# A change to a kernel

A Trainium2 kernel in raw Bass. Each change is traced through the code before it is run; then its result is given, and at the end why.

## The inputs

From the reference program:

~~~python
kernel_name = 'mk_adaln_d1_jaxref_r4_17a8f1'
_drawn_inputs = setup_inputs
def setup_inputs(seed: int=0):
    np.random.seed(seed)
    _w = jnp.asarray
    def _L0_attn_setup():
        import jax, jax.numpy as jnp
        import numpy as np
        B, S, D_MODEL, D_K = (4, 512, 256, 1)
        D_QKV = D_MODEL * D_K
        MASK_NEG = -9000000000000000.0
        def _scaled_dot_product_attention(q, k, v):
            d_k = k.shape[-1]
            scores = jnp.einsum('bqd,bkd->bqk', q, k) / jnp.sqrt(jnp.float32(d_k))
            scores = jnp.triu(scores, k=0)
            scores = jnp.where(scores == 0, MASK_NEG, scores)
            attn = jax.nn.softmax(scores, axis=-1)
            return jnp.einsum('bqk,bkd->bqd', attn, v)
        key = jax.random.key(seed)
        kx, kw = jax.random.split(key)
        x = jax.random.normal(kx, (B, S, D_MODEL), dtype=jnp.float32)
        W = jax.random.normal(kw, (D_MODEL, 3 * D_QKV), dtype=jnp.float32) * (1.0 / np.sqrt(D_MODEL))
        return {'x': x, 'W': W}
    _L0_attn_in = _L0_attn_setup()
    def _L0_ffn_setup():
        import jax, jax.numpy as jnp
        import numpy as np
        TOP_K = 2
        key = jax.random.key(seed)
        k1, k2, k3, k4, k5 = jax.random.split(key, 5)
        B, S, D, F, E = (2, 256, 256, 512, 8)
        return {'x': jax.random.normal(k1, (B, S, D), dtype=jnp.float32), 'router_kernel_DE': jax.random.normal(k2, (D, E), dtype=jnp.float32) * 0.02, 'kernel_gating_EDF': jax.random.normal(k3, (E, D, F), dtype=jnp.float32) * 0.02, 'kernel_up_EDF': jax.random.normal(k4, (E, D, F), dtype=jnp.float32) * 0.02, 'kernel_down_EFD': jax.random.normal(k5, (E, F, D), dtype=jnp.float32) * 0.02}
    _L0_ffn_in = _L0_ffn_setup()
    _L0_c = _w((lambda *s: np.random.randn(*s).astype(np.float32) * 0.05)(4, 256))
    _L0_wmod = _w((lambda *s: np.random.randn(*s).astype(np.float32) * 0.05)(256, 6 * 256) * 256 ** (-0.5))
    _d = {'L0_attn_x': _L0_attn_in['x'], 'L0_attn_W': _L0_attn_in['W'], 'L0_ffn_router_kernel_DE': _L0_ffn_in['router_kernel_DE'], 'L0_ffn_kernel_gating_EDF': _L0_ffn_in['kernel_gating_EDF'], 'L0_ffn_kernel_up_EDF': _L0_ffn_in['kernel_up_EDF'], 'L0_ffn_kernel_down_EFD': _L0_ffn_in['kernel_down_EFD'], 'L0_c': _L0_c, 'L0_wmod': _L0_wmod}
    _x0 = _d['L0_attn_x']
    _d['L0_attn_x'] = jax.random.normal(jax.random.fold_in(jax.random.key(seed), 1), (4, 1024, 256), dtype=_x0.dtype)
    del _x0
    return _d
def setup_inputs(seed=0):
    import zlib
    import numpy as np
    out = dict(_drawn_inputs(seed))
    spreads = {}
    factors = {'L0_ffn_router_kernel_DE': 8.0,
     'L0_ffn_kernel_gating_EDF': 8.0,
     'L0_ffn_kernel_up_EDF': 8.0,
     'L0_ffn_kernel_down_EFD': 8.0}
    for name, (base, spread) in spreads.items():
        noise = np.random.default_rng([zlib.crc32(name.encode()), seed]).standard_normal(out[name].shape)
        drawn = base * np.exp(spread * noise) if base else spread * noise
        out[name] = jnp.asarray(drawn.astype(out[name].dtype))
    for name, factor in factors.items():
        out[name] = (out[name] * factor).astype(out[name].dtype)
    return out
~~~

## The kernel

This version passes the check below. Parts that the changes do not touch are left out, as marked.

~~~python
from contextlib import ExitStack
import concourse.bass as bass
from concourse import mybir
fp32 = mybir.dt.float32
bf16 = mybir.dt.bfloat16
i32 = mybir.dt.int32
f32r = mybir.dt.float32r
ALU = mybir.AluOpType
ACT = mybir.ActivationFunctionType
AX = mybir.AxisListType
P = 128
B, S, D = 4, 1024, 256
E, F = 8, 512
DC, FC = D // P, F // P
NT = S // P
HALF = S // 2
# ... lines 17 to 29 left out
ORDER = [0, 7, 1, 6, 2, 5, 3, 4]
# ... lines 31 to 39 left out
        self.first, self.later, self.end, self.n = first, later, end, buffers
# ... lines 41 to 57 left out
def main_uses():
    tp, misc = [], []
    for k in range(NT):
# ... lines 61 to 67 left out
        if k >= NT - OWN_H:
            tp.append(("h", k - (NT - OWN_H)))
    return tp, misc
TP_MAIN, MISC_MAIN = main_uses()
TPU = Uses([("v", 0), ("v", 1), ("v", 2), ("v", 3)] + TP_MAIN,
# ... lines 73 to 78 left out
SC_FREED = 3
def nth(batch, per_batch, k):
    return batch * per_batch + (k + 1)
def build(nc, x, attn_w, router, w_gate, w_up, w_down, cond, w_mod, out):
    ctx = ExitStack()
    with ctx:
        attention = ExitStack()
        def sb(name, shape, dt=fp32, stack=ctx):
            return stack.enter_context(nc.sbuf_tensor(name, shape, dt))
        def pb(name, shape):
            return ctx.enter_context(nc.psum_tensor(name, shape, fp32))
        def sem(name):
            return ctx.enter_context(nc.semaphore(name))
        rows_hbm = nc.dram_tensor("rows_hbm", [E * REG + P, ROW], fp32, kind="Internal").ap()
        sum_hbm = nc.dram_tensor("sum_hbm", [TOK + P, D], fp32, kind="Internal").ap()
        mod_hbm = nc.dram_tensor("mod_hbm", [B, 3 * D], fp32, kind="Internal").ap()
        gb_hbm = nc.dram_tensor("gb_hbm", [B, D], fp32, kind="Internal").ap()
        down_sb = sb("down_sb", [P, E, FC, D])
        ident = sb("ident", [P, P])
        before = sb("before", [P, P], bf16)
# ... lines 99 to 109 left out
        silu_c = sb("silu_c", [P, DC, B])
# ... lines 111 to 154 left out
        raw = sb("raw", [P, E, 2, DC * F], stack=attention)
# ... lines 156 to 159 left out
        attn_sb = parts[0].rearrange("p (c n) -> p c n", c=DC)
# ... lines 161 to 164 left out
        qv, pen = parts[5], parts[6]
        prob = parts[7].rearrange("p (r s) -> p r s", r=2)
        probT = parts[8].rearrange("p (r s) -> p r s", r=2)
        mod_rows = parts[9].rearrange("p (b j d) -> p b j d", b=B, j=3)
# ... lines 169 to 179 left out
        mod_flat = probT[0:B, 0, :].rearrange("b (j d) -> b j d", j=4)
# ... lines 181 to 190 left out
        grids = [fused, rest_grid]
        assert E * max(FIRST, NTT) <= F
        tp = [pb(f"tp{n}", [P, 512]) for n in range(2)]
        sc = [pb(f"sc{n}", [P, 1024]) for n in range(2)]
        po = pb("po", [P, 512])
        pmisc = pb("pmisc", [P, 512])
        attn_in, router_in, cond_in, wmod_in = sem("attn_in"), sem("router_in"), sem("cond_in"), sem("wmod_in")
        expert_in, pads_out, mod_out, mod_in = sem("expert_in"), sem("pads_out"), sem("mod_out"), sem("mod_in")
        consts_made, pool_done, dve_done = sem("consts_made"), sem("pool_done"), sem("dve_done")
        pool_passed = sem("pool_passed")
        setup_pe, setup_dve, setup_act = sem("setup_pe"), sem("setup_dve"), sem("setup_act")
        x_in, xr_in = sem("x_in"), [sem(f"xr_in{n}") for n in range(4)]
        veps_made, rstd_made, shift_made, xn_made = sem("veps_made"), sem("rstd_made"), sem("shift_made"), sem("xn_made")
        mod_now_made = sem("mod_now_made")
        tp_full, tp_free = [sem(f"tp_full{n}") for n in range(2)], [sem(f"tp_free{n}") for n in range(2)]
        sc_full, sc_free = [sem(f"sc_full{n}") for n in range(2)], [sem(f"sc_free{n}") for n in range(2)]
        po_full = sem("po_full")
        misc_full, misc_free = sem("misc_full"), sem("misc_free")
        hsum_made, wv_made = sem("hsum_made"), sem("wv_made")
        masked, exp_made, pm_made = sem("masked"), sem("exp_made"), sem("pm_made")
        x1_made, x1_stored = sem("x1_made"), [sem(f"x1_stored{n}") for n in range(2)]
        veps2_made, rstd2_made, shift2_made = sem("veps2_made"), sem("rstd2_made"), sem("shift2_made")
        xn2_made, h2_made = sem("xn2_made"), sem("h2_made")
        h2_rows_made = sem("h2_rows_made")
        routed_exp, exp_routed = sem("routed_exp"), sem("exp_routed")
        seen_made = sem("seen_made")
        chosen_made, slots_made, scattered = sem("chosen_made"), sem("slots_made"), sem("scattered")
        rows_sent = sem("rows_sent")
        high_made, low_made = sem("high_made"), sem("low_made")
        table_made, padded = sem("table_made"), sem("padded")
        hin_in = [sem(f"hin_in{n}") for n in range(UN)]
        hTp_full, hinT_high, hinT_made = sem("hTp_full"), sem("hinT_high"), sem("hinT_made")
        gu_full, act_made, fused_made = sem("gu_full"), sem("act_made"), sem("fused_made")
        fTp_full, fusedT_made, y_full, y_made = sem("fTp_full"), sem("fusedT_made"), sem("y_full"), sem("y_made")
        extra_made = sem("extra_made")
        y_out = [sem(f"y_out{n}") for n in range(UN)]
        gb_in = [sem(f"gb_in{n}") for n in range(UN)]
        out_done = sem("out_done")
        block = ctx.enter_context(nc.Block())
        wmod_sb = qv[:, 0:DC * 6 * D].rearrange("p (c n) -> p c n", c=DC)
        cond_sb = pen[0:B, 0:D]
        out_rows = out.rearrange("b s d -> (b s) d")
        x_rows = x.rearrange("b s d -> (b s) d")
# ... lines 234 to 249 stand in the diff
            def batch(b, first, last):
                if not last:
                    for n in range(2):
                        sp.wait_ge(sc_full[n], nth(b, SC_USES, 1))
                    sp.dma_start(xb[:, :, :], x[bass.ds(b + 1, 1), :, :].rearrange("a (t p) d -> p (a t) d", p=P)
                                 ).then_inc(x_in, 16)
                for pos in range(-1, NT):
# ... lines 257 to 260 left out
                        sp.dma_start(xr[:, (pos + 1) % 4, :], x_rows[bass.ds(tile * P, P), :]
                                     ).then_inc(xr_in[(pos + 1) % 4], 16)
                    if pos >= 0:
# ... lines 264 to 275 stand in the diff
            batch(B - 1, False, True)
            def load_rows(t, n):
                at = sp.value_load(tile_row_i[0:1, bass.ds(t, 1)], min_val=0, max_val=DUMMY)
# ... lines 279 to 300 left out
            sp.wait_ge(pads_out, 32)
# ... lines 302 to 311 left out
        def _(pool):
            done = [0]
            def link(ins):
                done[0] += 1
                ins.then_inc(pool_done, 1)
                pool.wait_ge(pool_done, done[0])
# ... lines 318 to 326 left out
            link(pool.affine_select(out=upper[:, :], in_=upper[:, :], compare_op=ALU.is_ge, fill=0.0, base=0,
                                    pattern=[[1, P]], channel_multiplier=-1))
            link(pool.memset(before[:, :], 1.0))
            link(pool.affine_select(out=before[:, :], in_=before[:, :], compare_op=ALU.is_ge, fill=0.0, base=-1,
# ... lines 331 to 336 left out
            link(pool.affine_select(out=lower8[:, :, :], in_=lower8[:, :, :], compare_op=ALU.is_ge, fill=0.0, base=0,
                                    pattern=[[1, E], [-1, E]], channel_multiplier=0))
            link(pool.memset(pad_row[:, :], 0.0))
            for dst, pattern, n, base, per_row in (
# ... lines 341 to 347 left out
                link(pool.tensor_copy(dst, int_tmp[:, 0:n]))
# ... lines 349 to 351 left out
            pool.wait_ge(mod_in, 16)
            pool.wait_ge(attn_in, 16)
            def mod_row(b, n):
                return mod_rows[:, bass.ds(b, 1), n, :].rearrange("p a d -> p (a d)")
            def scale_wv(b):
                for c in range(DC):
                    ins = pool.tensor_tensor(wv_sb[:, c, :], attn_sb[:, c, 2 * D:3 * D], mod_row(b, 0), ALU.mult)
                ins.then_inc(wv_made, 1)
            def send_rows(b, c, tiles):
                if 0 in tiles:
                    if c == 0:
                        pool.wait_ge(h2_rows_made, nth(b, 3, 2))
                        passed()
                        pool.wait_ge(slots_made, nth(b, 1, 0))
                    else:
                        pool.wait_ge(scattered, b * (16 * 2 * NT) + 16 * NT)
                    passed()
                    link(pool.tensor_copy(h2_rows[:, :, D:D + 3], extra[:, c, :, :]))
                for t in tiles:
                    pool.indirect_dma_start(
                        out=rows_hbm[:, :], out_offset=bass.IndirectOffsetOnAxis(ap=slot_i[:, c, t:t + 1], axis=0),
                        in_=h2_rows[:, t, :], in_offset=None).then_inc(scattered, 16)
                if c == 1 and NT - 1 in tiles:
                    pool.wait_ge(scattered, b * (16 * 2 * NT) + 16 * 2 * NT)
                    passed()
                    pool.sem_inc(rows_sent, 1)
# ... lines 378 to 381 left out
            def modulate_h2(b, pos):
                pool.wait_ge(xn2_made, nth(b, NT, pos + 2))
                passed()
                link(pool.tensor_tensor(h2[:, ORDER[pos], :], h2[:, ORDER[pos], :], mod_row(b, 2), ALU.mult))
                pool.tensor_tensor(h2[:, ORDER[pos], :], h2[:, ORDER[pos], :], mod_row(b, 1), ALU.add
                                   ).then_inc(h2_made, 1)
            def batch(b, first, last):
# ... lines 389 to 406 stand in the diff
                    modulate_h2(b, pos)
                if not first:
                    send_rows(b - 1, 1, range(NT // 2, NT))
# ... lines 410 to 416 left out
            for n in range(2, 2 * E, 4):
                pool.wait_ge(high_made, n + 1)
                pool.tensor_tensor(low[:, n // 2, n % 2, :], raw[:, n // 2, n % 2, :], high[:, n // 2, n % 2, :].bitcast(fp32),
                                   ALU.subtract).then_inc(low_made, 1)
            def take_extra(t, n, arrived):
                pool.wait_ge(hin_in[n], arrived)
# ... lines 423 to 430 left out
            def send_y(t, n, sent=None):
# ... lines 432 to 436 left out
                pool.indirect_dma_start(
                    out=sum_hbm[:, :], out_offset=bass.IndirectOffsetOnAxis(ap=place_i[:, n, 0:1], axis=0),
                    in_=y_sb[:, n, :], in_offset=None, compute_op=ALU.add).then_inc(y_out[n], 16)
            for n in range(2):
                pool.wait_ge(x1_stored[n], 16 * (NTT // 2) + 16)
            pool.wait_ge(pads_out, 32)
            for t in range(UN):
                take_extra(t, t, 16)
            send_rows(B - 1, 0, range(NT))
# ... lines 446 to 451 left out
            for u in range(UN):
                in_turn(0, u)
                send_rows(B - 1, 1, range(u * NT // UN, (u + 1) * NT // UN))
# ... lines 455 to 464 left out
        def _(act):
            act.wait_ge(setup_pe, 1)
            act.activation(silu_c[:, :, :].rearrange("p c b -> p (c b)"), pmisc[:, 0:DC * B], ACT.Silu
                           ).then_inc(setup_act, 1)
            def normalise(b, tiles):
                act.wait_ge(shift_made, nth(b, 1, 0))
                for t in tiles:
                    act.activation(xb[:, t, :], xb[:, t, :], ACT.Identity, bias=shift[:, t:t + 1],
                                   scale=rstd[:, t:t + 1]).then_inc(xn_made, 1)
            normalise(0, range(NT))
            act.wait_ge(consts_made, 2)
            def h2T_out(b, it, pos):
                act.wait_ge(tp_full[TPU.buf(it, ("h", pos))], TPU.full(it, ("h", pos)))
                act.copy(h2T[:, pos % 2, :], tp[TPU.buf(it, ("h", pos))][:, 0:D]
# ... lines 479 to 500 left out
            def batch(b, first, last):
                act.wait_ge(mod_now_made, nth(b, 1, 0))
                for half in range(2):
                    act.wait_ge(sc_full[0], nth(b, SC_USES, half))
                    act.activation(hT[:, 0, half * HALF:(half + 1) * HALF], sc[0][:, half * HALF:(half + 1) * HALF],
                                   ACT.Identity, bias=mod_now[:, 0:1], scale=mod_now[:, DC:DC + 1]
                                   ).then_inc(sc_free[0], 1)
# ... lines 508 to 511 left out
                act.copy(qT[:, 0, :], sc[0][:, :]).then_inc(sc_free[0], 1)
# ... lines 513 to 515 left out
                def v_out(i):
                    n = TPU.buf(b, ("v", i))
                    act.wait_ge(tp_full[n], TPU.full(b, ("v", i)))
                    act.copy(v_sb[:, 2 * i:2 * i + 2, :].rearrange("p t d -> p (t d)"), tp[n][:, :]
                             ).then_inc(tp_free[n], 1)
                def exponentials(pos):
# ... lines 522 to 526 left out
                    if qi > 0:
                        act.activation(pm_rows[:, pos, 0:qi], negmax[:, pos:pos + 1].to_broadcast([P, qi]),
# ... lines 529 to 539 left out
                for k in range(NT):
                    if k == 4 and not first:
                        ranks_out(b, last)
                    for g, n in groups_of(k):
                        u = TPU.buf(b, ("p", k, g))
                        act.wait_ge(tp_full[u], TPU.full(b, ("p", k, g)))
                        act.copy(probT[:, k % 2, g * P:(g + n) * P], tp[u][:, 0:n * P]).then_inc(tp_free[u], 1)
# ... lines 547 to 552 left out
                        copy_inner_rows(b - 1)
                    if k >= 2:
                        normalise_x1(b, k - 2)
                    if k >= NT - OWN_H:
# ... lines 557 to 564 stand in the diff
            batch(B - 1, False, True)
            def high_part(n):
                act.copy(high[:, n // 2, n % 2, :], raw[:, n // 2, n % 2, :]).then_inc(high_made, 1)
            normalise_x1(B - 1, NT - 2)
            h2T_out(B - 1, B, 4)
            act.wait_ge(po_full, B * NT)
            act.wait_ge(expert_in, 16 * 3 * E)
# ... lines 572 to 588 left out
            def silu(t, par):
                act.wait_ge(gu_full, t + 1)
                act.activation(act_sb[:, par, :], sc[0][:, par * F:(par + 1) * F], ACT.Silu).then_inc(act_made, 1)
            def fused_out(t, par):
                act.wait_ge(fTp_full, t + 1)
                act.copy(fusedT[:, par, :], tp[1][:, :]).then_inc(fusedT_made, 1)
# ... lines 595 to 605 left out
        def _(dve):
            done = [0]
            def link(ins):
                done[0] += 1
                ins.then_inc(dve_done, 1)
                dve.wait_ge(dve_done, done[0])
            def counted(ins):
                done[0] += 1
                ins.then_inc(dve_done, 1)
# ... lines 615 to 627 stand in the diff
                dve.tensor_scalar(veps[:, :], mv[:, :, 1], EPS, None, ALU.add).then_inc(veps_made, 1)
            def ln_shift(b):
# ... lines 630 to 636 stand in the diff
            dve.tensor_copy(wT[:, 0, :], sc[0][:, :]).then_inc(setup_dve, 1)
            dve.wait_ge(setup_pe, 3)
            dve.tensor_scalar(qk_sb[:, :, :].rearrange("p c d -> p (c d)"), po[:, :], -float(D) ** -0.5, None, ALU.mult
                              ).then_inc(setup_dve, 1)
            dve.wait_ge(setup_pe, 4)
            cols = mod_cols[:, :, :].rearrange("p j b -> p (j b)")
            link(dve.tensor_copy(cols, pmisc[:, 0:2 * DC * B]))
# ... lines 644 to 665 stand in the diff
                buf = sc[pos % 2]
                dve.wait_ge(sc_full[pos % 2], nth(b, SC_USES, 3 + pos // 2))
                if pos >= 2:
                    use = ("p", pos - 2, groups_of(pos - 2)[-1][0])
                    dve.wait_ge(tp_full[TPU.buf(b, use)], TPU.full(b, use))
                link(dve.tensor_tensor(buf[:, 0:P], buf[:, 0:P], upper[:, :], ALU.mult))
                link(dve.tensor_scalar(pen[:, 0:w], buf[:, 0:w], 0.0, -MASK_NEG, ALU.is_equal, ALU.mult))
                dve.tensor_tensor_reduce(out=prob[:, pos % 2, 0:w], in0=buf[:, 0:w], in1=pen[:, 0:w], scale=1.0,
                                         scalar=-MASK_NEG if qi > 0 else -LOWEST, op0=ALU.add, op1=ALU.min,
                                         accum_out=negmax[:, pos:pos + 1]).then_inc(masked, 1)
            def normaliser(b, k):
                qi = ORDER[k]
                dve.wait_ge(exp_made, nth(b, NT, k))
                if qi > 0:
                    dve.wait_ge(pm_made, nth(b, NT - 1, sum(1 for q in ORDER[:k] if q > 0)))
                    link(dve.scalar_tensor_tensor(out=rowsum[:, k:k + 1], in0=pm_rows[:, k, 0:1],
                                                  scalar=float(P * qi), in1=rowsum[:, k:k + 1],
                                                  op0=ALU.mult, op1=ALU.add))
                link(dve.reciprocal(rinv[:, k:k + 1], rowsum[:, k:k + 1]))
            def residual(b, pos):
# ... lines 686 to 689 left out
                dve.scalar_tensor_tensor(out=x1[:, pos % 2, :], in0=po[:, 0:D], scalar=rinv[:, pos:pos + 1],
                                         in1=xr[:, pos % 4, :], op0=ALU.mult, op1=ALU.add).then_inc(x1_made, 1)
# ... lines 692 to 694 left out
                dve.tensor_scalar(veps2[:, pos % 2:pos % 2 + 1], mv2[:, pos % 2, 1:2], EPS, None, ALU.add
                                  ).then_inc(veps2_made, 1)
            def shift_of(b, pos):
                dve.wait_ge(rstd2_made, nth(b, NT, pos))
                n = pos % 2
                dve.scalar_tensor_tensor(out=shift2[:, n:n + 1], in0=mv2[:, n, 0:1], scalar=-1.0, in1=rstd2[:, n:n + 1],
                                         op0=ALU.mult, op1=ALU.mult).then_inc(shift2_made, 1)
# ... lines 702 to 704 left out
            def batch(b, first, last):
# ... lines 706 to 708 left out
                                ).then_inc(mod_now_made, 1)
                dve.wait_ge(mod_now_made, nth(b, 1, 0))
                for half in range(2):
                    dve.wait_ge(sc_full[1], nth(b, SC_USES, half))
# ... lines 713 to 718 stand in the diff
                    logits_out(b, 3)
                dve.wait_ge(sc_full[1], nth(b, SC_USES, 2))
                dve.tensor_copy(qT[:, 1, :], sc[1][:, :]).then_inc(sc_free[1], 1)
                if not first:
# ... lines 723 to 725 left out
                dve.wait_ge(sc_free[0], b * SC_FREED + 2)
                dve.tensor_reduce(hsum[:, :, :].rearrange("p c t -> p (c t)"),
                                  hT[:, :, :].rearrange("p c (t s) -> p (c t) s", s=P), AX.X, ALU.add
# ... lines 729 to 734 left out
                dve.wait_ge(misc_full, MISCU.full(b, "vsum"))
                dve.tensor_copy(vsum[:, :], pmisc[0:NT, 0:D]).then_inc(misc_free, 1)
                dve.wait_ge(misc_free, MISCU.read(b, "vsum"))
                normaliser(b, 0)
# ... lines 739 to 761 stand in the diff
            def tiles_in(rows, into, ends, grid):
                g3 = grid[:, 0, 0:E * NTT].rearrange("p (e m) -> p e m", e=E)
                g8 = grid[:, 0, 0:E * E].rearrange("p (a b) -> p a b", a=E)
                link(dve.tensor_tensor(g3, rows.unsqueeze(2).to_broadcast([P, E, NTT]),
                                       steps32[:, :].unsqueeze(1).to_broadcast([P, E, NTT]), ALU.is_gt))
                link(dve.tensor_reduce(into, g3, AX.X, ALU.add))
                link(dve.tensor_tensor(g8, lower8[:, :, :], into.unsqueeze(1).to_broadcast([P, E, E]), ALU.mult))
                link(dve.tensor_reduce(ends, g8, AX.X, ALU.add))
            def entries(t0, t1, ends, at0, t_less, grid):
# ... lines 771 to 774 left out
                link(dve.tensor_tensor(ge, tile_no[:, t0:t1].unsqueeze(2).to_broadcast([1, n, E]),
                                       ends.unsqueeze(1).to_broadcast([1, n, E]), ALU.is_ge))
                link(dve.tensor_tensor(gs, ge, jump[0:1, :].unsqueeze(1).to_broadcast([1, n, E]), ALU.mult))
                link(dve.tensor_reduce(ex, ge, AX.X, ALU.add))
                link(dve.tensor_reduce(row, gs, AX.X, ALU.add))
                link(dve.scalar_tensor_tensor(out=row, in0=tile_no[:, t0:t1], scalar=float(P), in1=row,
                                              op0=ALU.mult, op1=ALU.add))
                if t_less:
                    link(dve.tensor_scalar(row, row, float(-P * t_less), None, ALU.add))
                    link(dve.scalar_tensor_tensor(out=row, in0=at0.to_broadcast([1, n]), scalar=float(P), in1=row,
                                                  op0=ALU.mult, op1=ALU.add))
# ... lines 786 to 789 left out
            def first_tiles():
                dve.wait_ge(misc_free, MISCU.read(B - 1, "rank"))
                link(dve.tensor_scalar(full_count[:, :], counts, float(P - 1), None, ALU.subtract))
# ... lines 793 to 796 left out
                link(dve.tensor_tensor(full_of[:, 0:E], full_end[:, 1:E + 1], full_end[:, 0:E], ALU.subtract))
                link(dve.tensor_scalar(jump[:, :], full_of[:, 0:E], float(-P), float(REG), ALU.mult, ALU.add))
                entries(0, FIRST, full_end[0:1, 1:E + 1], None, 0, grids[0])
            def rest_tiles(part):
                if part == 0:
                    tiles_in(counts, tiles_of[:, :], rest_end[:, :], grids[1])
                    link(dve.tensor_tensor(pad_at[:, :], counts[0:1, :], region[0:1, :], ALU.add))
                    dve.tensor_copy(pad_i[:, :], pad_at[:, :]).then_inc(table_made, 1)
                    return
                link(dve.tensor_tensor(rest_end[:, :], rest_end[:, :], full_end[:, 1:E + 1], ALU.subtract))
                link(dve.tensor_scalar(rest_end[:, :], rest_end[:, :], float(FIRST), None, ALU.add))
                link(dve.tensor_tensor(jump[:, :], full_of[:, 1:E + 1], tiles_of[:, :], ALU.subtract))
                link(dve.tensor_scalar(jump[:, :], jump[:, :], float(P), float(REG), ALU.mult, ALU.add))
# ... lines 810 to 812 left out
            rank3 = choice_rank[:, :].unsqueeze(1).to_broadcast([P, NT, E])
            region3 = region[:, :].unsqueeze(1).to_broadcast([P, NT, E])
            def wide(s):
                return s.unsqueeze(2).to_broadcast([P, NT, E])
            def route_logits(b, it):
                dve.wait_ge(misc_free, MISCU.read(it, ("lg", NT - 1)))
                link(dve.tensor_reduce(s0, lg[:, :, :], AX.X, ALU.max))
                dve.tensor_tensor(p3, lg[:, :, :], wide(s0), ALU.subtract).then_inc(routed_exp, 1)
            def route_choice(b, c):
                if c == 0:
                    dve.wait_ge(exp_routed, nth(b, 2, 0))
                    link(dve.tensor_reduce(s0, p3, AX.X, ALU.add))
                    link(dve.reciprocal(s1, s0))
                    link(dve.tensor_tensor(p3, p3, wide(s1), ALU.mult))
                top, one_hot = (s0, s1)[c], pick[:, c, :, :]
                link(dve.tensor_reduce(top, p3, AX.X, ALU.max))
                link(dve.tensor_tensor(t3, p3, wide(top), ALU.is_equal))
                link(dve.tensor_tensor(t3, t3, rank3, ALU.mult))
                link(dve.tensor_reduce(s3, t3, AX.X, ALU.max))
                link(dve.tensor_tensor(one_hot, t3, wide(s3), ALU.is_equal))
                if c == 0:
                    link(dve.scalar_tensor_tensor(out=p3, in0=one_hot, scalar=-2.0, in1=p3, op0=ALU.mult, op1=ALU.add))
                    return
                dve.tensor_tensor(chosen[:, :, :], pick[:, 0, :, :], pick[:, 1, :, :], ALU.add).then_inc(chosen_made, 1)
                dve.tensor_tensor(s2, s1, s0, ALU.subtract).then_inc(routed_exp, 1)
            def route_slots(b, it):
                dve.wait_ge(rows_sent, nth(b, 1, 0))
                for c in range(2):
                    counted(dve.tensor_copy(extra[:, c, :, 1:3], token_of[:, bass.ds(b * NT, NT), :]))
                dve.wait_ge(misc_free, MISCU.read(it, "rank"))
                counted(dve.tensor_tensor(t3, rank_sb[:, 0:NT, :], region3, ALU.add))
                dve.wait_ge(exp_routed, nth(b, 2, 1))
                link(dve.tensor_scalar(s3, s2, 1.0, None, ALU.add))
                link(dve.reciprocal(s0, s3))
                counted(dve.tensor_copy(extra[:, 0, :, 0], s0))
                counted(dve.tensor_tensor(extra[:, 1, :, 0], s2, s0, ALU.mult))
                dve.wait_ge(dve_done, done[0])
                for c in range(2):
                    link(dve.tensor_tensor(q3, t3, pick[:, c, :, :], ALU.mult))
                    link(dve.tensor_reduce(slot[:, :], q3, AX.X, ALU.add))
                    ins = dve.tensor_copy(slot_i[:, c, :], slot[:, :])
                    if c == 0:
                        link(ins)
                ins.then_inc(slots_made, 1)
                link(dve.tensor_reduce(added[:, :], chosen[:, :, :].rearrange("p t e -> p e t"), AX.X, ALU.add))
                dve.tensor_tensor(seen[:, :], seen[:, :], added[:, :], ALU.add).then_inc(seen_made, 1)
# ... lines 859 to 864 left out
            def low_part(n):
                dve.wait_ge(high_made, n + 1)
                dve.tensor_tensor(low[:, n // 2, n % 2, :], raw[:, n // 2, n % 2, :], high[:, n // 2, n % 2, :].bitcast(fp32),
                                  ALU.subtract).then_inc(low_made, 1)
# ... lines 869 to 881 left out
            route_choice(B - 1, 0)
            route_choice(B - 1, 1)
            low_part(5)
            route_slots(B - 1, B)
# ... lines 886 to 890 left out
            def rows_out(t, par):
                dve.wait_ge(hTp_full, t + 1)
                dve.tensor_copy(hinT[:, par, 0, :], tp[0][:, 0:D]).then_inc(hinT_high, 1)
                dve.wait_ge(hinT_high, t + 1)
                dve.tensor_tensor(hinT[:, par, 1, :], tp[0][:, 0:D], hinT[:, par, 0, :].bitcast(fp32), ALU.subtract
                                  ).then_inc(hinT_made, 1)
            def product(t, par):
                dve.wait_ge(act_made, t + 1)
                dve.tensor_tensor(fused[:, par, :], act_sb[:, par, :], sc[1][:, par * F:(par + 1) * F], ALU.mult
                                  ).then_inc(fused_made, 1)
            def y_to_sbuf(t, n, sent, arrived):
# ... lines 902 to 905 left out
                dve.wait_ge(gb_in[n], arrived)
                dve.scalar_tensor_tensor(out=y_sb[:, n, :], in0=(po if n % 2 == 0 else pmisc)[:, 0:D],
                                         scalar=row_weight[:, n, :], in1=gb_rows[:, n, :],
                                         op0=ALU.mult, op1=ALU.mult).then_inc(y_made, 1)
# ... lines 910 to 915 left out
            def step(t, u, sent, arrived):
                product(t + 1, (u + 1) % 2)
                rows_out(t + 2, u % 2)
                y_to_sbuf(t - 1, (u - 1) % UN, sent, arrived)
# ... lines 920 to 930 left out
        def _(pe):
            pe.wait_ge(consts_made, 1)
            pe.wait_ge(cond_in, 16)
            for c in range(DC):
                mm = pe.transpose(pmisc[:, c * B:(c + 1) * B], cond_sb[:, c * P:(c + 1) * P], ident[0:B, 0:B])
            mm.then_inc(setup_pe, 1)
            pe.wait_ge(attn_in, 16)
            for j in range(2):
                for f in range(DC):
                    for c in range(DC):
                        o = (j * DC + f) * D + c * P
                        mm = pe.transpose(sc[0][:, o:o + P], attn_sb[:, c, j * D + f * P:j * D + (f + 1) * P], ident[:, :])
            mm.then_inc(setup_pe, 1)
            pe.wait_ge(setup_dve, 1)
            for i in range(DC):
                for f in range(DC):
                    mm = pe.matmul(po[:, i * D:(i + 1) * D], hT[:, 0, f * D + i * P:f * D + (i + 1) * P],
                                   hT[:, 0, (DC + f) * D:(DC + f + 1) * D], start=(f == 0), stop=(f == DC - 1))
            mm.then_inc(setup_pe, 1)
            pe.wait_ge(setup_act, 1)
            pe.wait_ge(wmod_in, 16)
            for j in range(2 * DC):
                for c in range(DC):
                    mm = pe.matmul(pmisc[:, j * B:(j + 1) * B], wmod_sb[:, c, j * P:(j + 1) * P], silu_c[:, c, :],
                                   start=(c == 0), stop=(c == DC - 1))
            mm.then_inc(setup_pe, 1)
# ... lines 957 to 963 stand in the diff
            def h2_transposed(b, it, pos):
                u = ("h", pos)
                pe.wait_ge(h2_made, nth(b, NT, pos))
                pe.wait_ge(tp_free[TPU.buf(it, u)], TPU.full(it, u))
                for c in range(DC):
                    mm = pe.transpose(tp[TPU.buf(it, u)][:, c * P:(c + 1) * P], h2[:, ORDER[pos], c * P:(c + 1) * P],
                                      ident[:, :])
                mm.then_inc(tp_full[TPU.buf(it, u)], 1)
            def logits(it_h, it, pos):
                pe.wait_ge(tp_free[TPU.buf(it_h, ("h", pos))], TPU.read(it_h, ("h", pos)))
                pe.wait_ge(misc_free, MISCU.full(it, ("lg", pos)))
                for c in range(DC):
                    mm = pe.matmul(pmisc[:, 0:E], h2T[:, pos % 2, c * P:(c + 1) * P], router_sb[:, c, :],
                                   start=(c == 0), stop=(c == DC - 1))
                mm.then_inc(misc_full, 1)
            def scores(b, pos):
                qi = ORDER[pos]
                w = (NT - qi) * P
                if pos >= 2:
                    pe.wait_ge(masked, nth(b, NT, pos - 2))
                for o in range(0, w, 512):
                    n = min(512, w - o)
                    for c in range(DC):
                        mm = pe.matmul(sc[pos % 2][:, o:o + n], qT[:, c, qi * P:(qi + 1) * P],
                                       hT[:, c, qi * P + o:qi * P + o + n], start=(c == 0), stop=(c == DC - 1))
                mm.then_inc(sc_full[pos % 2], 1)
            def values(b, pos):
                qi = ORDER[pos]
                pe.wait_ge(x1_made, nth(b, NT, pos))
                for g, n in groups_of(pos):
                    u = ("p", pos, g)
                    pe.wait_ge(tp_free[TPU.buf(b, u)], TPU.read(b, u))
                    for i in range(n):
                        j = g + i
                        mm = pe.matmul(po[:, 0:D], probT[:, pos % 2, j * P:(j + 1) * P], v_sb[:, qi + j, :],
                                       start=(j == 0), stop=(j == NT - 1 - qi and qi == 0))
                if qi > 0:
                    pe.wait_ge(misc_free, MISCU.read(b, ("pm", pos)))
                    mm = pe.matmul(po[:, 0:D], pmT[:, pos % 2, :], vsum[:, :], start=False, stop=True)
                mm.then_inc(po_full, 1)
            def v_product(b, i):
                u = ("v", i)
                pe.wait_ge(tp_free[TPU.buf(b, u)], TPU.full(b, u))
                for t in (2 * i, 2 * i + 1):
                    for c in range(DC):
                        mm = pe.matmul(tp[TPU.buf(b, u)][:, (t % 2) * D:(t % 2 + 1) * D], hT[:, c, t * P:(t + 1) * P],
                                       wv_sb[:, c, :], start=(c == 0), stop=(c == DC - 1))
                mm.then_inc(tp_full[TPU.buf(b, u)], 1)
            def ranks(b, it, counts):
# ... lines 1013 to 1020 left out
                n = NT + 1 if counts else NT
                if counts:
                    for t in range(NT):
                        pe.matmul(pmisc[:, NT * E:(NT + 1) * E], ones[:, :], chosen[:, t, :], start=False, stop=False)
# ... lines 1025 to 1033 stand in the diff
                        pe.wait_ge(xn_made, nth(b, NT, t))
                        for c in range(DC):
                            mm = pe.transpose(sc[c][:, t * P:(t + 1) * P], xb[:, t, c * P:(c + 1) * P], ident[:, :])
                            if t == (half + 1) * NT // 2 - 1:
                                mm.then_inc(sc_full[c], 1)
                if not first:
                    values(b - 1, NT - 1)
                for f in range(DC):
                    for c in range(DC):
                        pe.wait_ge(sc_free[c], b * SC_FREED + 2)
                    for half in range(2):
                        for c in range(DC):
                            mm = pe.matmul(sc[f][:, half * HALF:(half + 1) * HALF], qk_sb[:, c, f * P:(f + 1) * P],
                                           hT[:, c, half * HALF:(half + 1) * HALF], start=(c == 0), stop=(c == DC - 1))
                    mm.then_inc(sc_full[f], 1)
# ... lines 1049 to 1067 stand in the diff
                pe.wait_ge(misc_free, MISCU.full(b, "vsum"))
                for c in range(DC):
                    mm = pe.matmul(pmisc[0:NT, 0:D], hsum[:, c, :], wv_sb[:, c, :],
                                   start=(c == 0), stop=(c == DC - 1))
                mm.then_inc(misc_full, 1)
# ... lines 1073 to 1076 left out
                for k in range(NT):
                    qi = ORDER[k]
                    if 1 <= k and k + 1 < NT:
                        scores(b, k + 1)
                    if k == 4 and not first:
                        ranks(b - 1, b, last)
# ... lines 1083 to 1087 left out
                    for g, n in groups_of(k):
                        u = ("p", k, g)
                        pe.wait_ge(tp_free[TPU.buf(b, u)], TPU.full(b, u))
                        for i in range(n):
                            mm = pe.transpose(tp[TPU.buf(b, u)][:, i * P:(i + 1) * P],
                                              prob[:, k % 2, (g + i) * P:(g + i + 1) * P], ident[:, :])
                        mm.then_inc(tp_full[TPU.buf(b, u)], 1)
# ... lines 1095 to 1113 left out
            pe.wait_ge(expert_in, 16 * 3 * E)
# ... lines 1115 to 1117 left out
            def rows_t(t, n, arrived, first=False):
                pe.wait_ge(hin_in[n], arrived)
                if not first:
                    pe.wait_ge(hinT_made, t)
                for c in range(DC):
                    mm = pe.transpose(tp[0][:, c * P:(c + 1) * P], hin[:, n, c * P:(c + 1) * P], ident[:, :])
                mm.then_inc(hTp_full, 1)
            def gate_up(t, par, e, early=False):
# ... lines 1126 to 1128 left out
                for w in range(2):
                    for c in range(DC):
                        for x_low, w_low in ((0, 0), (0, 1), (1, 0)):
                            part = low if w_low else high
                            rhs = part[:, bass.ds(e, 1), w, c * F:(c + 1) * F].rearrange("p a f -> p (a f)")
                            mm = pe.matmul(sc[w][:, par * F:(par + 1) * F],
                                           hinT[:, par, x_low, c * P:(c + 1) * P], rhs,
                                           start=(c == 0 and not x_low and not w_low), stop=(c == DC - 1 and x_low == 1))
                mm.then_inc(gu_full, 1)
            def fused_t(t, par, first=False):
# ... lines 1139 to 1141 left out
                for f in range(FC):
                    mm = pe.transpose(tp[1][:, f * P:(f + 1) * P], fused[:, par, f * P:(f + 1) * P], ident[:, :])
                mm.then_inc(fTp_full, 1)
            def down(t, par, e, early=False):
# ... lines 1146 to 1148 left out
                for f in range(FC):
                    mm = pe.matmul((po if par == 0 else pmisc)[:, 0:D], fusedT[:, par, f * P:(f + 1) * P],
                                   down_sb[:, bass.ds(e, 1), f, :].rearrange("p a d -> p (a d)"),
                                   start=(f == 0), stop=(f == FC - 1))
                mm.then_inc(y_full, 1)
# ... lines 1154 to 1161 left out
            def step(t, u, gate_e, down_e, arrived, early=False):
                gate_up(t + 1, (u + 1) % 2, gate_e)
                fused_t(t, u % 2)
                rows_t(t + 2, (u + 2) % UN, arrived)
# ... lines 1166 to 1202 left out
~~~

## The check

Each version is built for the chip and then run in the instruction-level simulator with its race detector on. The run must end, and the outputs must be finite and agree with the reference within bounds. A version can fail by a data race, a semaphore race, a deadlock, NaN or inf, wrong values, a read of memory that it has not written, or a refusal by the build. The simulator fills memory that was never written with NaN and refuses most reads of bytes that still belong to an earlier tile. The race detector takes semaphore waits and drains, with what follows from them, as order. Queue order serves between TensorE's matmuls and transposes, except in the row-tile case below; on another engine it does not order a compute instruction's write after an earlier compute instruction's read, whatever the distance. It also counts as data races, when nothing orders them, two engines on one PSUM bank and 32-partition quadrant, reads included; two matmuls from different row tiles of one tiling mode into one bank and quadrant; and two Pool instructions in which different Q7 cores both read or both write the same 16 partitions, the cores being counted from each operand's start partition. A wait on an engine's compute instruction covers its earlier compute instructions. Most reads of SBUF or PSUM bytes last written under another tensor's name are refused, padding included.

## Change 1, to the kernel above

~~~diff
--- before.py
+++ after.py
@@ -234,16 +234,18 @@
         @block.sync
         def _(sp):
             sp.dma_start(cond_sb, cond[:, :]).then_inc(cond_in, 16)
+            sp.dma_start(attn_sb[:, :, :], attn_w.rearrange("(c p) n -> p c n", p=P)).then_inc(attn_in, 16)
             sp.dma_start(xb[:, :, :], x[0, :, :].rearrange("(t p) d -> p t d", p=P)).then_inc(x_in, 16)
-            sp.dma_start(attn_sb[:, :, :], attn_w.rearrange("(c p) n -> p c n", p=P)).then_inc(attn_in, 16)
             sp.dma_start(wmod_sb, w_mod.rearrange("(c p) n -> p c n", p=P)).then_inc(wmod_in, 16)
             sp.dma_start(router_sb[:, :, :], router.rearrange("(c p) n -> p c n", p=P)).then_inc(router_in, 16)
             sp.wait_ge(setup_dve, 4)
             sp.dma_start(mod_hbm[:, :], mod_flat[:, 0:3, :].rearrange("b j d -> b (j d)")).then_inc(mod_out, 16)
             sp.dma_start(gb_hbm[:, :], mod_flat[:, 3, :]).then_inc(mod_out, 16)
             sp.wait_ge(mod_out, 32)
-            sp.dma_start(mod_rows[:, :, :, :].rearrange("p b j d -> p (b j d)"),
-                         mod_hbm.rearrange("b n -> (b n)").unsqueeze(0).to_broadcast([P, B * 3 * D])).then_inc(mod_in, 16)
+            for b0, b1 in ((0, 1), (1, B)):
+                sp.dma_start(mod_rows[:, b0:b1, :, :].rearrange("p b j d -> p (b j d)"),
+                             mod_hbm[b0:b1, :].rearrange("b n -> (b n)").unsqueeze(0).to_broadcast([P, (b1 - b0) * 3 * D])
+                             ).then_inc(mod_in, 16)
             sp.wait_ge(consts_made, 2)
             sp.dma_start(rows_hbm[DUMMY:DUMMY + P, :], pad_row[:, :]).then_inc(pads_out, 16)
             sp.dma_start(sum_hbm[TOK:TOK + P, :], pad_row[:, 0:D]).then_inc(pads_out, 16)
@@ -264,12 +266,12 @@
                         sp.wait_ge(x1_made, nth(b, NT, pos + 1))
                         tile = b * NT + ORDER[pos]
                         sp.dma_start(sum_hbm[bass.ds(tile * P, P), :], x1[:, pos % 2, :]).then_inc(x1_stored[pos % 2], 16)
-                if first:
-                    for e in range(E):
-                        for dst, src in ((raw[:, e, 0, :].rearrange("p (c n) -> p c n", c=DC), w_gate),
-                                         (raw[:, e, 1, :].rearrange("p (c n) -> p c n", c=DC), w_up),
-                                         (down_sb[:, e, :, :], w_down)):
-                            sp.dma_start(dst, src[e].rearrange("(c p) n -> p c n", p=P)).then_inc(expert_in, 16)
+                        if first:
+                            for e in range(pos * E // NT, (pos + 1) * E // NT):
+                                for dst, src in ((raw[:, e, 0, :].rearrange("p (c n) -> p c n", c=DC), w_gate),
+                                                 (raw[:, e, 1, :].rearrange("p (c n) -> p c n", c=DC), w_up),
+                                                 (down_sb[:, e, :, :], w_down)):
+                                    sp.dma_start(dst, src[e].rearrange("(c p) n -> p c n", p=P)).then_inc(expert_in, 16)
             batch(0, True, False)
             with sp.Fori(1, B - 1) as b:
                 batch(b, False, False)
@@ -389,18 +391,20 @@
                 pool.sem_clear(pool_done)
                 done[0] = 0
                 for k in range(1, NT):
-                    if k == 4 and not last:
+                    if k == 2 and not last:
                         pool.wait_ge(veps_made, nth(b + 1, 1, 0))
                         pool.tensor_tensor(rstd[:, :], veps[:, :], minus_half[:, :], ALU.pow).then_inc(rstd_made, 1)
                     inverse_deviation(b, k - 1)
+                    if k == 2 and first:
+                        pool.wait_ge(mod_in, 32)
                     if k == 2 and not last:
                         pool.wait_ge(misc_full, MISCU.full(b, "vsum"))
                         passed()
                         scale_wv(b + 1)
                     if k >= 3:
                         modulate_h2(b, k - 3)
-                    if 4 <= k < 7 and not first:
-                        send_rows(b - 1, (k - 4) // 2, range((k % 2) * NT // 2, (k % 2 + 1) * NT // 2))
+                    if k >= 5 and not first:
+                        send_rows(b - 1, (k - 5) // 2, range(((k - 5) % 2) * NT // 2, ((k - 5) % 2 + 1) * NT // 2))
                 modulate_h2(b, NT - 3)
                 inverse_deviation(b, NT - 1)
                 for pos in (NT - 2, NT - 1):
@@ -557,8 +561,8 @@
                         h2T_out(b, b, k - (NT - OWN_H))
                     if k in (1, 3) and not first:
                         route_exp(b - 1, k // 2)
-                    if k >= 5 and not last:
-                        normalise(b + 1, (range(0, 3), range(3, 6), range(6, 8))[k - 5])
+                    if k >= 4 and not last:
+                        normalise(b + 1, range((k - 4) * NT // 4, (k - 3) * NT // 4))
             batch(0, True, False)
             with act.Fori(1, B - 1) as b:
                 batch(b, False, False)
@@ -615,13 +619,11 @@
             for s, n in ((tp_free[0], 1), (tp_free[1], 1), (xn2_made, 2), (x1_stored[0], 16),
                          (x1_stored[1], 16)):
                 dve.nop().then_inc(s, n)
-            def ln_stats(b, tiles):
+            def ln_stats(b):
                 dve.wait_ge(x_in, b * 16 + 16)
-                for t in tiles:
+                for t in range(NT):
                     counted(dve.bn_stats(stats[:, t, :], xb[:, t, :]))
                 dve.wait_ge(dve_done, done[0])
-                if NT - 1 not in tiles:
-                    return
                 for t in range(NT):
                     counted(dve.bn_aggr(mv[:, t, :], stats[:, t, :]))
                 dve.wait_ge(dve_done, done[0])
@@ -630,7 +632,7 @@
                 dve.wait_ge(rstd_made, nth(b, 1, 0))
                 dve.scalar_tensor_tensor(out=shift[:, :], in0=mv[:, :, 0], scalar=-1.0, in1=rstd[:, :],
                                          op0=ALU.mult, op1=ALU.mult).then_inc(shift_made, 1)
-            ln_stats(0, range(NT))
+            ln_stats(0)
             ln_shift(0)
             dve.wait_ge(setup_pe, 2)
             wT = hT
@@ -644,22 +646,23 @@
             n = DC * B
             dve.tensor_scalar(cols[:, n:2 * n], cols[:, n:2 * n], 1.0, None, ALU.add).then_inc(setup_dve, 1)
             dve.wait_ge(setup_dve, 3)
-            dve.wait_ge(setup_pe, 5)
-            link(dve.tensor_copy(mod_flat[:, :, :].rearrange("b j d -> b (j d)"), sc[1][0:B, :]))
-            link(dve.tensor_scalar(mod_flat[:, 2, :], mod_flat[:, 2, :], 1.0, None, ALU.add))
-            gates = mod_flat[:, 0:4:3, :]
-            sign, size = (pen[0:B, n * 2 * D:(n + 1) * 2 * D].rearrange("p (j d) -> p j d", j=2) for n in range(2))
-            link(dve.tensor_scalar(sign, gates, 0.0, 2.0, ALU.is_ge, ALU.mult))
-            link(dve.tensor_scalar(sign, sign, 1.0, None, ALU.subtract))
-            link(dve.tensor_scalar(size, gates, -1.0, None, ALU.mult))
-            link(dve.tensor_tensor(size, gates, size, ALU.max))
-            link(dve.tensor_scalar(size, size, 0.25, None, ALU.max))
-            dve.tensor_tensor(gates, size, sign, ALU.mult).then_inc(setup_dve, 1)
-            dve.wait_ge(setup_dve, 4)
             for s in (x1_made, misc_free, rows_sent, seen_made):
                 dve.nop().then_inc(s, 1)
+            def gates():
+                dve.wait_ge(setup_pe, 5)
+                for n in range(2):
+                    link(dve.tensor_copy(mod_flat[:, 2 * n:2 * n + 2, :].rearrange("b j d -> b (j d)"), tp[n][0:B, :]))
+                link(dve.tensor_scalar(mod_flat[:, 2, :], mod_flat[:, 2, :], 1.0, None, ALU.add))
+                ga_gb = mod_flat[:, 0:4:3, :]
+                sign, size = (pen[0:B, n * 2 * D:(n + 1) * 2 * D].rearrange("p (j d) -> p j d", j=2) for n in range(2))
+                link(dve.tensor_scalar(sign, ga_gb, 0.0, 2.0, ALU.is_ge, ALU.mult))
+                link(dve.tensor_scalar(sign, sign, 1.0, None, ALU.subtract))
+                link(dve.tensor_scalar(size, ga_gb, -1.0, None, ALU.mult))
+                link(dve.tensor_tensor(size, ga_gb, size, ALU.max))
+                link(dve.tensor_scalar(size, size, 0.25, None, ALU.max))
+                dve.tensor_tensor(ga_gb, size, sign, ALU.mult).then_inc(setup_dve, 1)
+                dve.wait_ge(setup_dve, 4)
             dve.wait_ge(consts_made, 2)
-            dve.wait_ge(mod_in, 16)
             def mask(b, pos):
                 qi = ORDER[pos]
                 w = (NT - qi) * P
@@ -713,6 +716,8 @@
                     dve.tensor_scalar(hT[:, 1, half * HALF:(half + 1) * HALF], sc[1][:, half * HALF:(half + 1) * HALF],
                                       mod_now[:, DC + 1:DC + 2], mod_now[:, 1:2], ALU.mult, ALU.add
                                       ).then_inc(sc_free[1], 1)
+                if first:
+                    gates()
                 if not first:
                     shift_of(b - 1, NT - 2)
                     residual(b - 1, NT - 1)
@@ -739,23 +744,24 @@
                 if not first:
                     logits_out(b, 7)
                     route_logits(b - 1, b)
+                if not last:
+                    ln_stats(b + 1)
                 for k in range(1, NT):
                     if k + 1 < NT:
                         mask(b, k + 1)
                     if k >= NT - OWN_LG:
                         logits_out(b, k - (NT - OWN_LG))
-                    if k == 4 and not first:
-                        route_slots(b - 1, b)
                     if k >= 2:
                         shift_of(b, k - 2)
                     residual(b, k - 1)
                     normaliser(b, k)
-                    if k in (1, 2) and not first:
-                        route_choice(b - 1, k - 1)
-                    if k in (1, 3) and not last:
-                        ln_stats(b + 1, range(k // 2 * NT // 2, (k // 2 + 1) * NT // 2))
-                    if k == 5 and not last:
+                    if k == 2 and not first:
+                        for c in range(2):
+                            route_choice(b - 1, c)
+                    if k == 3 and not last:
                         ln_shift(b + 1)
+                    if k == 4 and not first:
+                        route_slots(b - 1, b)
                     if k == 6 and last:
                         first_tiles()
             counts = rank_sb[:, NT, :]
@@ -957,7 +963,7 @@
             for half in range(2):
                 for c in range(DC):
                     o = 2 * D + half * 512
-                    mm = pe.matmul(sc[1][0:B, half * 512:(half + 1) * 512], silu_c[:, c, :],
+                    mm = pe.matmul(tp[half][0:B, :], silu_c[:, c, :],
                                    wmod_sb[:, c, o:o + 512], start=(c == 0), stop=(c == DC - 1))
             mm.then_inc(setup_pe, 1)
             pe.wait_ge(router_in, 16)
@@ -1025,9 +1031,7 @@
                 pe.matmul(pmisc[:, 0:n * E].rearrange("p (t e) -> p t e", e=E), ones[:, :],
                           seen[:, :].unsqueeze(1).to_broadcast([P, n, E]), start=False, stop=True).then_inc(misc_full, 1)
             def batch(b, first, last):
-                if first:
-                    pe.wait_ge(setup_dve, 4)
-                else:
+                if not first:
                     pe.wait_ge(masked, nth(b - 1, NT, NT - 1))
                 for half in range(2):
                     for t in range(half * NT // 2, (half + 1) * NT // 2):
@@ -1049,19 +1053,25 @@
                     if not first:
                         h2_transposed(b - 1, b, 4 + f)
                         logits(b - 1 if f == 0 else b, b, 3 + f)
+                if first:
+                    for f in range(DC):
+                        pe.wait_ge(sc_free[f], b * SC_FREED + 3)
+                    scores(b, 0)
+                    scores(b, 1)
+                    pe.wait_ge(setup_dve, 4)
                 pe.wait_ge(wv_made, nth(b, 1, 0))
                 v_product(b, 0)
                 v_product(b, 1)
                 if not first:
                     h2_transposed(b - 1, b, 6)
-                for f in range(DC):
-                    pe.wait_ge(sc_free[f], b * SC_FREED + 3)
-                scores(b, 0)
-                if not first:
+                    for f in range(DC):
+                        pe.wait_ge(sc_free[f], b * SC_FREED + 3)
+                    scores(b, 0)
                     logits(b, b, 5)
                 v_product(b, 2)
                 v_product(b, 3)
-                scores(b, 1)
+                if not first:
+                    scores(b, 1)
                 if not first:
                     logits(b, b, 6)
                 pe.wait_ge(hsum_made, nth(b, 1, 0))
~~~

### Trace

1. The diff, hunk by hunk:
 - SP setup: `attn_sb` is loaded before `xb`. The `mod_rows` broadcast becomes two DMAs, batch 0 and batches 1 to 3, each adding 16 to `mod_in`.
 - SP batch: expert loads move inside the `pos` loop (`raw`, `down_sb`, `expert_in`).
 - Pool: `rstd` moves to k == 2, `mod_in` 32 is waited at k == 2 of the first batch, and `send_rows` starts at k = 5.
 - ACT: `normalise` starts at k = 4, two tiles at a time.
 - DVE: `ln_stats` runs whole and moves before the k loop. `gates()` moves into batch 0 and reads `tp[0]`, `tp[1]`. The wait on `mod_in` goes. `ln_shift`, `route_choice` and `route_slots` move.
 - PE: the gate products go to `tp`. The `setup_dve` 4 wait moves behind `scores(0, 1)`.

2. SP load swap. `attn_in` and `x_in` are separate semaphores with one DMA each at that time. The swap changes nothing that a waiter sees.

3. `tp` as the gate buffer. `tp[half][0:B, :]` is 512 fp32, one bank. `gates()` waits `setup_pe` 5 and copies `tp[n]` to `mod_flat[:, 2n:2n+2, :]`, 512 columns each, the same halves as before. Could `v_product(0, 0)` overwrite `tp[0]` first, since `tp_free` is primed by nops? PE reaches it only after `pe.wait_ge(setup_dve, 4)`, which the last gate instruction raises behind its links. Closed.

4. PE's first batch without the early wait. `sc[0]` was read by the `wT` copy, and PE waited `setup_dve` 1 for that. `sc[1]` now has no setup use. `qk_sb` is written by DVE at `setup_dve` 2; PE reads it after `sc_free[c]` reaches 2, and `sc_free[1]` is raised by later DVE instructions, which cover it. `po` is next written in `values`, behind `x1_made`, whose nop follows `dve.wait_ge(setup_dve, 3)`. `pmisc` likewise waits for `misc_free`.

5. Does the late `gates()` deadlock? DVE needs `sc_full[1]`, PE needs `xn_made`, ACT needs `shift_made`; none of these needs `setup_dve` 4. SP stalls at `sp.wait_ge(setup_dve, 4)`, but x of batch 0, `attn_w`, `w_mod` and the router are already issued. `scores(0, 0)` needs `sc_free` 3 from the two `qT` copies; DVE's comes after `gates()`. There is no cycle.

6. Removed `dve.wait_ge(mod_in, 16)`. `mod_flat` is `probT[0:B, 0, :]`, which the stores to `mod_hbm` and `gb_hbm` read and ACT overwrites at k = 0. Any `mod_in` increment comes after `sp.wait_ge(mod_out, 32)`; Pool waits on `mod_in`, then raises `wv_made`; PE waits for that before its probability transposes, and ACT waits for `tp_full` from those. The stores are therefore ordered before the overwrite. `sign` and `size` lie in `pen`, columns 0 to 1023; `cond_sb` there was read before `setup_pe` 1, and `mask` follows on DVE after `setup_dve` 4.

7. The split broadcast. SP issues the batch 0 DMA and at once the batches 1 to 3 DMA, with no wait between:
`for b0, b1 in ((0, 1), (1, B)):` … `.then_inc(mod_in, 16)`.
Pool still has `pool.wait_ge(mod_in, 16)` before its `scale_wv` definition, and the next wait is 32 at k == 2. Which increments make up the first 16? The destinations span 128 partitions, so by the Trainium skill's DMA page a DMA's 16 comes from engines that finish independently, completion is not FIFO per issuing engine, and two DMAs in flight sharing one semaphore let the wait for the first be filled by the second's completions.

8. Values: the first DMA brings 768 floats per partition, the second 2304. `mod_in` can read 16 with the first complete, with the second complete, or with a mixture. So the wait at 16 does not identify batch 0. Pool then reads `mod_row(0, 0)` in the wv product for batch 0, which PE awaits at `wv_made` 1; that read is meant to rest on this wait, and 32 is waited only afterwards. Does any other line order the two DMAs? The only SP wait nearby, `sp.wait_ge(mod_out, 32)`, precedes both, and `consts_made` has nothing to do with them. Nothing closes this.

9. Contrast with the other shared DMA semaphores in printed lines: `mod_out` and `pads_out` are waited at their full 32, `expert_in` at 16*3*E, `scattered` for c = 0 at its whole total before c = 1 is issued. `xr_in` and `x1_stored` are split per buffer. Only `mod_in` is waited part-way with both in flight.

10. Expert loads: pos*8//8 gives one expert per pos, 24 DMAs in all, and the waiters want 16*24. `raw` and `down_sb` have no other user in the printed attention lines; the definition of `parts` is left out.

11. `ln_stats(b + 1)` earlier: it waits `x_in` (b+1)*16+16, and SP issues that load after `sc_full` of half 1, when PE has read `xb`. ACT rewrites `xb` only after `shift_made`, behind the statistics. Pool's `rstd` at k = 2 waits `veps_made`, raised before DVE's k loop, and DVE's `ln_shift` at k = 3 waits for it. Tile ranges at k = 4 to 7 are 0-1, 2-3, 4-5, 6-7.

12. Routing: `route_choice` for both c runs at DVE k = 2, ACT serves `route_exp` at k = 1 and 3, ranks come at k = 4, `route_slots` at the end of DVE k = 4, and Pool sends at k = 5 (c 0, first half), 6 (c 0, second), 7 (c 1, first), with the last half after the loop. All eight tiles of each c are sent, and no wait points forward round a circle.

13. The one open finding is step 7: a wait at 16 on `mod_in` that either of two unordered DMAs' increments can meet. It is present on every schedule as a semaphore race, and the possible stale read of `mod_rows` follows from it. The forecast is that the check reports a semaphore race at Pool's first `mod_in` wait.

Verdict before the run: it fails with a semaphore race (chance of passing: 7 in 100).

### Result

The version failed with a semaphore race.

~~~text
SemaphoreRace: Pool (I-840) waits for semaphore $107 mod_in >= 16, which can be met by SP (I-61) (incremented it to 16) and also by SP (I-62) (incremented it to 32): on hardware the wait may pass after either.
~~~

## Trying a fix

Steps 7 and 8 already found this fault: I-61 and I-62 are the two `mod_rows` broadcasts, and Pool's I-840 is its first wait, `mod_in` >= 16, which either can meet. Batch 0 needs a count of its own; a second semaphore keeps the split load.

~~~diff
--- before.py
+++ after.py
@@ -199,4 +199,5 @@
         consts_made, pool_done, dve_done = sem("consts_made"), sem("pool_done"), sem("dve_done")
         pool_passed = sem("pool_passed")
+        mod_rest_in = sem("mod_rest_in")
         setup_pe, setup_dve, setup_act = sem("setup_pe"), sem("setup_dve"), sem("setup_act")
         x_in, xr_in = sem("x_in"), [sem(f"xr_in{n}") for n in range(4)]
@@ -243,8 +244,8 @@
             sp.dma_start(gb_hbm[:, :], mod_flat[:, 3, :]).then_inc(mod_out, 16)
             sp.wait_ge(mod_out, 32)
-            for b0, b1 in ((0, 1), (1, B)):
+            for arrived, b0, b1 in ((mod_in, 0, 1), (mod_rest_in, 1, B)):
                 sp.dma_start(mod_rows[:, b0:b1, :, :].rearrange("p b j d -> p (b j d)"),
                              mod_hbm[b0:b1, :].rearrange("b n -> (b n)").unsqueeze(0).to_broadcast([P, (b1 - b0) * 3 * D])
-                             ).then_inc(mod_in, 16)
+                             ).then_inc(arrived, 16)
             sp.wait_ge(consts_made, 2)
             sp.dma_start(rows_hbm[DUMMY:DUMMY + P, :], pad_row[:, :]).then_inc(pads_out, 16)
@@ -397,5 +398,5 @@
                     inverse_deviation(b, k - 1)
                     if k == 2 and first:
-                        pool.wait_ge(mod_in, 32)
+                        pool.wait_ge(mod_rest_in, 16)
                     if k == 2 and not last:
                         pool.wait_ge(misc_full, MISCU.full(b, "vsum"))
~~~

Each semaphore now receives 16 from one DMA only, so 16 on `mod_in` means batch 0's rows have landed, and 16 on `mod_rest_in` covers the other batches before `scale_wv(1)` reads them. The cost is one more semaphore. All printed readers of `mod_rows` run on Pool behind these waits. The remaining risk is a fault the first message hid, in the moved gates, statistics or routing, where some lines are left out. Chance of passing: 77 in 100.

The patched version passed the check.

The run confirms that the race is gone and that no second fault shows in the check; the patched version was not run on a chip. The patch cures the fault: each wait for 16 is now the full count of one DMA. It adds no wait, keeps the two broadcasts in flight together and gives up no part of the change. The change's other hunks passed together; none was tested alone.

## Why change 1 failed

The deciding rule is stated by the Trainium skill's DMA page: DMAs in flight complete in no fixed order, and two that share one semaphore can fill each other's count. Before the change one DMA filled `mod_rows`, so 16 was the whole count.

A chip is exposed too: the early wait could pass while batch 0's rows are partly stale, and `scale_wv`, which reads `mod_row(b, 0)`, could use them. That follows from the page; not run. The first `scale_wv` call is left out, so that it directly follows the wait is likely.

The trace in hindsight. The forecast was right. Steps 7 and 8 decided it.

Step 8's read of `mod_row(0, 0)` and step 10's `raw` rest partly on left-out lines. The patched version shows that the moved `gates()`, the dropped DVE wait on `mod_in` and the reordered routing cause no failure in the simulator.

To carry over. When one DMA is split into two that add to the same semaphore, check every wait below the new total. If the second DMA's increments are ordered neither after that wait nor after the first DMA's increments, a part-way count does not say which DMA has landed. Then wait for the full total, order the second DMA after the wait or after the first DMA's completion, or give each part its own semaphore.
